# A change to a kernel

A Trainium2 kernel in raw Bass. Each change is traced through the code before it is run; then its result is given, and at the end why.

## The inputs

From the reference program:

~~~python
kernel_name = 'mk_flamingo_gated_d1_seqx_r4_1e1a6c'
~~~

The reference program's inputs, by name, type and shape:

~~~text
x: float32 [8, 256, 512]
ctx_2048: float32 [8, 256, 512]
g_xattn: float32 [1]
g_ffn: float32 [1]
L0_xattn_theta_w: float32 [128, 256]
L0_xattn_theta_b: float32 [128]
L0_xattn_phi_w: float32 [128, 256]
L0_xattn_phi_b: float32 [128]
L0_xattn_g_w: float32 [128, 256]
L0_xattn_g_b: float32 [128]
L0_xattn_ln_gamma: float32 [128, 512]
L0_xattn_ln_beta: float32 [128, 512]
L0_xattn_out_w: float32 [256, 128]
L0_xattn_out_b: float32 [256]
L0_ffn_w1: float32 [2048, 512]
L0_ffn_w2: float32 [2048, 512]
L0_ffn_w3: float32 [512, 2048]
~~~

## The kernel

This version passes the check below. Parts that the changes do not touch are left out, as marked.

~~~python
from contextlib import ExitStack
import concourse.bass as bass
from concourse import mybir
F32 = mybir.dt.float32
BF16 = mybir.dt.bfloat16
F32R = mybir.dt.float32r
ALU = mybir.AluOpType
ACT = mybir.ActivationFunctionType
AX_X = mybir.AxisListType.X
P = 128
ROUND = 1.5 * 2.0 ** 23
LN_EPS = 1e-5
RMS_EPS = 1e-6
QUANT_EPS = 1e-5
QMAX = 127.0
class Tally:
    def __init__(self, sem):
        self.sem, self.n = sem, 0
    def inc(self, ins):
        ins.then_inc(self.sem, 1)
        self.n += 1
    def wait(self, eng):
        eng.wait_ge(self.sem, self.n)
def gated_cross_attention_bitffn(nc, x, ctx_in, pack_a, pack_b, pack_c, w1t, w2t, w3t, out):
    B, D, T = x.shape
    L = pack_b.shape[1] // 4
    FF = w1t.shape[1]
    DH = D // P
    TC = T // P
    NT = B * DH
    NU = NT // 2
    KI = T // P
    KF = FF // P
    FC = FF // 512
    WCOLS = KI * FF
    WCH = WCOLS // 4
    WP = WCOLS // 8
    HF = FF // 2
# ... lines 39 to 44 left out
    with ExitStack() as ctx:
        def sb(name, shape, dt=F32):
            return ctx.enter_context(nc.sbuf_tensor(name, shape, dt))
        def ps(name, shape, dt=F32):
            return ctx.enter_context(nc.psum_tensor(name, shape, dt))
        def sem(name):
            return ctx.enter_context(nc.semaphore(name))
        stage = sb("stage", [P, 2 * WCOLS])
        wq = sb("wq", [P, 3 * WCOLS], BF16)
        x2 = sb("x2", [P, NT * T])
        c_sb = sb("c_sb", [P, 2, DH, T])
        xn = sb("xn", [P, DH, T])
        th = sb("th", [P, 2, T], F32R)
# ... lines 58 to 63 left out
        spill = nc.dram_tensor("spill", [P, TC * 3 * P], F32, kind="Internal").ap()
# ... lines 65 to 112 left out
        def turned_h(t):
            if t >= NT - 2:
                return (gs, probT)[t - (NT - 2)][:, :, :].rearrange("p a t -> p (a t)").bitcast(BF16)
            return hT[t % 2]
        xo = [stage[:, 4 * WP + k * T:4 * WP + (k + 1) * T] for k in range(2)]
        def result(t):
            return c_sb[:, 1, t - (NT - 2)] if t >= NT - 2 else xo[t % 2]
        junk = xn[:, :, :].rearrange("p h t -> p (h t)")
        banks = [ps(f"bank{n}", [P, 512]) for n in range(8)]
        b_th, b_ph, b_g, b_tx, b_st = banks[0], banks[1], banks[2], banks[3], banks[7]
        b_pt = [banks[4], banks[5]]
        def b_turn(i, c):
            return banks[2] if (i, c) == (B - 1, 2) else banks[4] if i == B - 1 and c == 3 else b_pt[c % 2]
        def first_block(i):
            return 2 if i == 1 else 1 if 2 <= i <= B - 3 else TC
        def by_blocks(i):
            return first_block(i) < TC
        def turn_no(i, c):
            return c + sum(first_block(j) for j in range(i))
        def block_no(i):
            return sum(TC - first_block(j) for j in range(i + 1))
        def turned_p(i, c):
            if c >= first_block(i):
                n = TC - first_block(i)
                return placed[:, 0:TC * n * P].rearrange("s (q k c r) -> s k q c r", q=4, k=n, c=TC)[:, c - first_block(i)]
            return c_sb[:, 0, 0] if (i, c) == (B - 1, 2) else probT[:, 0] if i == B - 1 and c == 3 else probT[:, c % 2]
        def b_sc(i, c):
            return banks[(4, 5, 6, 2)[c] if i == 0 else (0, 1, 4 if by_blocks(i - 1) else 0, 2)[c]]
        b_total = banks[6]
        def b_out(i, o):
            if i < B - 2:
                return (banks[5], banks[6])[o]
            return ((banks[2], banks[6]), (banks[6], banks[2]))[i - (B - 2)][o]
        b_dn = [banks[3], banks[7]]
        b_last = [banks[7], banks[0]]
        def b_down(t):
            return banks[6] if t == NT - 2 else b_dn[t % 2]
        pair0, pair1, pair2 = (banks[0], banks[1]), (banks[2], banks[6]), (banks[4], banks[5])
        def up_banks(n):
            if n < 8:
                return (pair0, pair2, pair0, pair2, pair0, pair1, pair2, pair0)[n]
            return (pair2, pair0, pair1)[(n - 8) % 3]
        (pa_loaded, pb_loaded, gw_loaded, pc_loaded, xa_loaded, ca_loaded, ident_made, gates_ready, xvar_ready, xrstd_ready, xn_ready, cb_made,
         xc_made, proj_done, th_ready, ph_ready, g_ready, thl_ready, phl_ready, sc_done, smax_ready, exp_done, rsum_ready,
         pnorm_ready, pT_done, pT_ready, tx_done, lmean_ready, mu_done, dev_ready, var_done, txvar_ready, txrstd_ready,
         gam_done, hn_ready, z_ready, out_done, x2_ready, wabs_done, wpart_ready, wtot_done, winv_ready, wround_done,
         wq_done) = [sem(n) for n in (
            "pa_loaded", "pb_loaded", "gw_loaded", "pc_loaded", "xa_loaded", "ca_loaded", "ident_made", "gates_ready", "xvar_ready",
            "xrstd_ready", "xn_ready", "cb_made", "xc_made", "proj_done", "th_ready", "ph_ready", "g_ready", "thl_ready",
            "phl_ready", "sc_done", "smax_ready", "exp_done", "rsum_ready", "pnorm_ready", "pT_done", "pT_ready", "tx_done",
            "lmean_ready", "mu_done", "dev_ready", "var_done", "txvar_ready", "txrstd_ready", "gam_done", "hn_ready",
            "z_ready", "out_done", "x2_ready", "wabs_done", "wpart_ready", "wtot_done", "winv_ready", "wround_done",
            "wq_done")]
        x_loaded = [sem(f"x_loaded{b}") for b in range(B)]
        c_loaded = [sem(f"c_loaded{s}") for s in range(2)]
        w_loaded = [[sem(f"w_loaded{k}{c}") for c in range(4)] for k in range(2)]
        (fvar_ready, y_ready, fr_ready, fqs_ready, xq_ready, s12_ready, up1_done, up2_done,
         sil_done, hm_done, sq_done, hms_ready, hr_ready, qs_ready, hq_ready, dn_done, xo_ready, tail_a_ready, tail_q_ready,
         last_stored) = [sem(n) for n in (
            "fvar_ready", "y_ready", "fr_ready", "fqs_ready", "xq_ready", "s12_ready",
            "up1_done", "up2_done", "sil_done", "hm_done", "sq_done", "hms_ready", "hr_ready", "qs_ready", "hq_ready",
            "dn_done", "xo_ready", "tail_a_ready", "tail_q_ready", "last_stored")]
        tail_q1_ready = sem("tail_q1_ready")
        blocks_ready, blocks_out, blocks_moved = sem("blocks_ready"), sem("blocks_out"), sem("blocks_moved")
        xT_loaded = [sem(f"xT_loaded{k}") for k in range(2)]
        hT_loaded = [[sem(f"hT_loaded{k}{h}") for h in range(2)] for k in range(2)]
        xo_free = [sem(f"xo_free{k}") for k in range(2)]
        dve_chain, pool_chain = sem("dve_chain"), sem("pool_chain")
        block = ctx.enter_context(nc.Block())
        def piece(k, p, n=1):
            at = (k % 2) * WCOLS + p * WP
            return stage[:, at:at + n * WP]
        @block.sync
        def _(sp):
            def load_x(b):
                sp.dma_start(x2[:, 2 * b * T:2 * (b + 1) * T].rearrange("p (h t) -> p h t", h=DH), x_v[b])\
                    .then_inc(x_loaded[b], 16)
            def load_c(b):
                if b >= 2:
                    sp.wait_ge(xc_made, 2 * (b - 1))
                sp.dma_start(c_sb[:, b % 2], c_v[b]).then_inc(c_loaded[b % 2], 16)
            def load_weight(k, c):
                n = w_views[k].shape[1] // 4
                if k == 2:
                    sp.wait_ge(wq_done, 2 * c + 2)
                dst = stage[:, (k % 2) * WCOLS + c * WCH:(k % 2) * WCOLS + (c + 1) * WCH]
                sp.dma_start(dst.rearrange("p (k f) -> p k f", k=n), w_views[k][:, n * c:n * (c + 1), :])\
                    .then_inc(w_loaded[k % 2][c], 16)
            def send_blocks(i):
                n = TC - first_block(i)
                sp.wait_ge(blocks_ready, block_no(i))
                if i >= 2:
                    sp.wait_ge(blocks_moved, 64 * (i - 1))
                sp.dma_start(spill[:, 0:TC * n * P], blocks[:, 0:TC * n * P]).then_inc(blocks_out, 16)
            def fetch_blocks(i):
                n = TC - first_block(i)
                sp.wait_ge(blocks_out, 16 * i)
                sp.wait_ge(tx_done, i)
                for k in range(4):
                    back = spill[:, k * n * P:(k + 1) * n * P].rearrange("(q b) r -> b q r", b=32)
                    sp.dma_start(placed[32 * k:32 * (k + 1), 0:TC * n * P].rearrange("b (q r) -> b q r", q=4), back)\
                        .then_inc(blocks_moved, 16)
            sp.dma_start(x2[:, 0:T], x_v[0][:, 0]).then_inc(xa_loaded, 16)
            sp.dma_start(c_sb[:, 0, 0], c_v[0][:, 0]).then_inc(ca_loaded, 16)
            sp.dma_start(x2[:, T:2 * T], x_v[0][:, 1]).then_inc(x_loaded[0], 16)
            sp.dma_start(c_sb[:, 0, 1], c_v[0][:, 1]).then_inc(c_loaded[0], 16)
            sp.dma_start(pb[:, 0:D], pack_b[:, 0:D]).then_inc(pb_loaded, 16)
            sp.dma_start(pb[:, D:2 * D], pack_b[:, D:2 * D]).then_inc(gw_loaded, 16)
            load_x(1)
            load_c(1)
            load_weight(0, 0)
            load_weight(0, 1)
            load_x(2)
            load_weight(0, 2)
            load_weight(0, 3)
            sp.dma_start(pc[:, :], pack_c).then_inc(pc_loaded, 16)
            load_c(2)
            load_weight(1, 0)
            load_x(3)
            load_weight(1, 1)
# ... lines 233 to 257 left out
            def turn_x(u):
                sp.wait_ge(xq_ready, u + 1)
                if u >= 2:
                    sp.wait_ge(up2_done, 8 * (u - 1))
                sp.dma_start_transpose(xT[u % 2].rearrange("p (n r) -> p n r", r=P), xq).then_inc(xT_loaded[u % 2], 16)
            def turn_h(t):
                for half in range(2):
                    if t < NT - 1:
                        sp.wait_ge(hq_ready, 2 * t + half + 1)
                    else:
                        sp.wait_ge((tail_q_ready, tail_q1_ready)[half], 1)
                    if 2 <= t < NT - 2 and half == 0:
                        sp.wait_ge(dn_done, t - 1)
                    lo, hi = half * HF, (half + 1) * HF
                    sp.dma_start_transpose(turned_h(t)[:, lo:hi].rearrange("p (n r) -> p n r", r=P), hq[t % 2][:, lo:hi])\
                        .then_inc(hT_loaded[t % 2][half], 16)
            def store(t):
                sp.wait_ge(xo_ready, t + 1)
                sp.dma_start(out_v[:, t:t + 1, :], result(t).rearrange("p (k t) -> p k t", k=1))\
                    .then_inc(xo_free[t % 2], 16)
# ... lines 278 to 294 left out
        def _(pool):
            G = nc.gpsimd
            link = Tally(pool_chain)
            G.memset(avg[:, :], 1.0 / P).then_inc(ident_made, 1)
            G.memset(ident[:, :], 0.0).then_inc(ident_made, 1)
            G.memset(neghalf[:, :], -0.5).then_inc(ident_made, 1)
            G.memset(neground[:, :], -ROUND).then_inc(ident_made, 1)
            pool.wait_ge(ident_made, 4)
            G.affine_select(out=ident[:, :], in_=ident[:, :], compare_op=ALU.not_equal, fill=1.0, base=0,
                            pattern=[[-1, P]], channel_multiplier=1).then_inc(ident_made, 1)
            def power(dst, src):
                return G.tensor_tensor(dst, src, neghalf[:, 0:src.shape[1]], ALU.pow)
            def x_root(i):
                pool.wait_ge(xvar_ready, 2 * i + 2)
                pool.wait_ge(xn_ready, 2 * i)
                link.inc(G.tensor_scalar(xve[:, :], xmv[:, :, 1], LN_EPS, 1.0, ALU.add, ALU.mult))
                link.inc(G.tensor_scalar(xneg[:, :], xmv[:, :, 0], -1.0, 1.0, ALU.mult, ALU.mult))
                link.wait(pool)
                power(xrs[:, :], xve[:, :]).then_inc(xrstd_ready, 1)
            def x_norm(b):
                pool.wait_ge(xrstd_ready, b + 2)
                pool.wait_ge(proj_done, 3 * b)
                for o in range(DH):
                    G.tensor_scalar(xn[:, o], x2[:, (2 * b + o) * T:(2 * b + o + 1) * T], xneg[:, o:o + 1], xrs[:, o:o + 1],
                                    ALU.add, ALU.mult).then_inc(xn_ready, 1)
            def x_root_first():
                for o in range(DH):
                    pool.wait_ge(xvar_ready, o + 1)
                    link.inc(G.tensor_scalar(xve[:, o:o + 1], xmv[:, o, 1:2], LN_EPS, 1.0, ALU.add, ALU.mult))
                    link.wait(pool)
                    power(xrs[:, o:o + 1], xve[:, o:o + 1]).then_inc(xrstd_ready, 1)
            def tx_root(i):
                pool.wait_ge(txvar_ready, i + 1)
                power(tsc[:, 5:6], tsc[:, 4:5]).then_inc(txrstd_ready, 1)
            def normalise(i, chunks=TC):
                pool.wait_ge(rsum_ready, i + 1)
                for c in range(2 if by_blocks(i) else chunks):
                    G.tensor_scalar(prob[:, i % 2, c], prob[:, i % 2, c], rsum[:, c:c + 1], 1.0, ALU.mult, ALU.mult)\
                        .then_inc(pnorm_ready, 1)
            def gated_context(i):
                if i < 2:
                    pool.wait_ge(gates_ready, 1)
                if i == 0:
                    pool.wait_ge(xn_ready, DH)
                pool.wait_ge(proj_done, 3 * i + 1)
                for o in range(DH):
                    at = c_sb[:, i % 2, o]
                    G.tensor_scalar(at, at, biases[:, 3 + o:4 + o], tg[:, 0:1], ALU.add, ALU.mult).then_inc(cb_made, 1)
            def weight_round(k, p):
                if p == 0:
                    pool.wait_ge(winv_ready, k + 1)
                G.tensor_scalar(piece(k, p), piece(k, p), winv[:, 0:1], ROUND, ALU.mult, ALU.add).then_inc(wround_done, 1)
            def rounds(k, lo, hi):
                for p in range(lo, hi):
                    weight_round(k, p)
            def prep_root(u):
                fmv, fsc = fmv_u[:, u % 2], fsc_u[:, u % 2]
                pool.wait_ge(fvar_ready, 2 * u + 2)
                link.inc(G.tensor_scalar(fsc[:, 0], fmv[:, :, 1], LN_EPS, 1.0, ALU.add, ALU.mult))
                link.wait(pool)
                link.inc(power(fsc[:, 1], fsc[:, 0]))
                link.wait(pool)
                link.inc(G.tensor_tensor(fsc[:, 4], fmv[:, :, 1], fsc[:, 1], ALU.mult))
                link.wait(pool)
                link.inc(G.tensor_tensor(fsc[:, 5], fsc[:, 4], fsc[:, 1], ALU.mult))
                link.wait(pool)
                link.inc(G.tensor_scalar(fsc[:, 2], fsc[:, 5], RMS_EPS, 1.0, ALU.add, ALU.mult))
                link.wait(pool)
                link.inc(power(fsc[:, 3], fsc[:, 2]))
                link.wait(pool)
                G.tensor_tensor(fsc[:, 7], fsc[:, 1], fsc[:, 3], ALU.mult).then_inc(fr_ready, 1)
            def prep_quant(u):
                y, fsc = y_sb[u % 2], fsc_u[:, u % 2]
                pool.wait_ge(fqs_ready, 2 * u + 2)
                for k in range(2):
                    link.inc(G.tensor_scalar(y[:, k], y[:, k], fsc[:, 11, k:k + 1], ROUND, ALU.mult, ALU.add))
                if u >= 1:
                    pool.wait_ge(xT_loaded[(u - 1) % 2], 16 * ((u - 1) // 2 + 1))
                link.wait(pool)
                G.tensor_scalar(xq, y[:, :, :].rearrange("p k t -> p (k t)"), -ROUND, 1.0, ALU.add, ALU.mult)\
                    .then_inc(xq_ready, 1)
            def root_h(t):
                pool.wait_ge(sq_done, 2 * t + 2)
                link.inc(G.tensor_tensor(hsc[:, 1:2], ssq[:, 0:1], ssq[:, 1:2], ALU.add))
                link.wait(pool)
                hms = G.tensor_scalar(hsc[:, 2:3], hsc[:, 1:2], 1.0 / FF, RMS_EPS, ALU.mult, ALU.add)
                hms.then_inc(hms_ready, 1)
                pool.wait_ge(hms_ready, t + 1)
                if t >= 1:
                    pool.wait_ge(qs_ready, t)
                power(hsc[:, 3:4], hsc[:, 2:3]).then_inc(hr_ready, 1)
            def root_last():
                pool.wait_ge(sq_done, 2 * NT)
                link.inc(G.tensor_tensor(hsc[:, 1:2], ssq[:, 0:1], ssq[:, 1:2], ALU.add))
                link.wait(pool)
                link.inc(G.tensor_scalar(hsc[:, 7:8], hsc[:, 1:2], 1.0 / FF, RMS_EPS, ALU.mult, ALU.add))
                link.wait(pool)
                pool.wait_ge(sq_done, 2 * NT + 1)
                G.tensor_scalar(hsc[:, 2:3], ssq[:, 2:3], 1.0 / FF, hsc[:, 7:8], ALU.mult, ALU.add).then_inc(hms_ready, 1)
                pool.wait_ge(hms_ready, NT)
                pool.wait_ge(qs_ready, NT - 1)
                power(hsc[:, 3:4], hsc[:, 2:3]).then_inc(hr_ready, 1)
            def quant_h(t):
                if t < 2:
                    pool.wait_ge(pT_done, turn_no(B - 2 + t, TC))
                pool.wait_ge(qs_ready, t + 1)
                h = h_sb[t % 2]
                for half in range(2):
                    part = h[:, half * HF:(half + 1) * HF]
                    link.inc(G.tensor_scalar(part, part, hsc[:, 5:6], ROUND, ALU.mult, ALU.add))
                for half in range(2):
                    lo, hi = half * HF, (half + 1) * HF
                    if t >= 2:
                        pool.wait_ge(hT_loaded[t % 2][half], 16 * (t // 2))
                    pool.wait_ge(pool_chain, link.n - 1 + half)
                    G.tensor_scalar(hq[t % 2][:, lo:hi], h[:, lo:hi], -ROUND, 1.0, ALU.add, ALU.mult).then_inc(hq_ready, 1)
            x_root_first()
            gated_context(0)
            x_root(1)
            for i in range(1, B):
                normalise(i - 1, TC - 1 if i == 1 else TC)
                gated_context(i)
                if i + 1 < B:
                    x_root(i + 1)
                if i == 7:
                    prep_quant(0)
                if 3 <= i <= 5:
                    rounds((i - 2) // 2, 4 * (i % 2), 4 * (i % 2) + 2)
                if i >= 2:
                    tx_root(i - 2)
                if i + 1 < B:
                    x_norm(i + 1)
                if i == 6:
                    prep_root(0)
                if i == 2:
                    rounds(0, 0, 4)
                elif 3 <= i <= 5:
                    rounds((i - 2) // 2, 4 * (i % 2) + 2, 4 * (i % 2) + 4)
                elif i == 7:
                    prep_root(1)
                    rounds(2, 0, 2)
            normalise(B - 1, 2)
            rounds(2, 2, 3)
            tx_root(B - 2)
            rounds(2, 3, 4)
            prep_quant(1)
            rounds(2, 4, 6)
            tx_root(B - 1)
            rounds(2, 6, 8)
            root_h(0)
            quant_h(0)
            prep_root(2)
            for t in range(2, NT):
                u = t // 2 + 1
                root_h(t - 1)
                quant_h(t - 1)
                if t % 2 == 0 and u < NU:
                    prep_quant(u)
                if t % 2 == 1 and u + 1 < NU:
                    prep_root(u + 1)
            root_last()
        @block.scalar
        def _(act):
            A = nc.scalar
            act.dma_start(pa[:, :], pack_a).then_inc(pa_loaded, 16)
            act.wait_ge(pa_loaded, 16)
            A.activation(tg[:, :], gates, ACT.Tanh).then_inc(gates_ready, 1)
            def weight_abs(k, p, n=2):
                act.wait_ge(w_loaded[k % 2][p // 2], 16 * (k // 2 + 1))
                at = k * WCOLS + p * WP
                column = p // 2 if k else {3: 3, 4: 4, 6: 5}[p]
                A.activation(wq[:, at:at + n * WP], piece(k, p, n), ACT.Abs, accum_out=wsum[:, k, column:column + 1])\
                    .then_inc(wabs_done, n)
            def weight_sign(k, p, n=2):
                act.wait_ge(wround_done, 8 * k + p + n)
                at = k * WCOLS + p * WP
                A.activation(wq[:, at:at + n * WP], piece(k, p, n), ACT.Sign, bias=neground[:, 0:1]).then_inc(wq_done, n)
            M, S = weight_abs, weight_sign
            weight_work = {
                0: (None,) * 3,
                1: ((M, 0, 3, 1), None, (M, 0, 4)),
                2: ((M, 0, 6), None, (M, 1, 0)),
                3: ((M, 1, 2), (M, 1, 4), (M, 1, 6)),
                4: ((S, 0, 0), (S, 0, 2), (S, 0, 4)),
                5: ((S, 0, 6), (M, 2, 0), (M, 2, 2)),
                6: ((M, 2, 4), (S, 1, 0), (M, 2, 6)),
                7: ((S, 1, 2), (S, 1, 4), (S, 1, 6)),
            }
            def slot(i, n):
                if weight_work[i][n] is not None:
                    step, *what = weight_work[i][n]
                    step(*what)
            def theta_high(i):
                act.wait_ge(proj_done, 3 * i + 1)
                A.activation(th[:, 0], b_th[:, :], ACT.Identity, bias=biases[:, 0:1]).then_inc(th_ready, 1)
            def phi_high(i):
                act.wait_ge(proj_done, 3 * i + 2)
                A.activation(ph[:, 0], b_ph[:, :], ACT.Identity, bias=biases[:, 1:2]).then_inc(ph_ready, 1)
            def g_copy(i):
                act.wait_ge(proj_done, 3 * i + 3)
                A.copy(gs[:, i % 2], b_g[:, :]).then_inc(g_ready, 1)
            def relu(i):
                act.wait_ge(hn_ready, i + 1)
                A.activation(hn[:, :], hn[:, :], ACT.Relu).then_inc(z_ready, 1)
            def p_copy(i, c):
                act.wait_ge(pT_done, turn_no(i, c) + 1)
                A.copy(turned_p(i, c), b_turn(i, c)[:, :]).then_inc(pT_ready, 1)
            def exp(i, c):
                act.wait_ge(smax_ready, 4 * i + c + 1)
                A.activation(prob[:, i % 2, c], b_sc(i, c)[:, :], ACT.Exp, bias=nmax[:, c:c + 1],
                             accum_out=esum[:, c:c + 1]).then_inc(exp_done, 1)
            def normalise(i):
                act.wait_ge(rsum_ready, i + 1)
                for c in range(2 if i else 3, TC):
                    at = prob[:, i % 2, c]
                    A.activation(at, at, ACT.Copy, scale=rsum[:, c:c + 1]).then_inc(pnorm_ready, 1)
            def center(u):
                act.wait_ge(fvar_ready, 2 * u + 2)
                if u >= 2:
                    act.wait_ge(xq_ready, u - 1)
                for k in range(2):
                    A.activation(y_sb[u % 2][:, k], x2[:, (2 * u + k) * T:(2 * u + k + 1) * T], ACT.Identity, scale=-1.0,
                                 bias=fmv_u[:, u % 2, k, 0:1]).then_inc(y_ready, 1)
            def silu(t, c):
                n, u, k = 4 * t + c, t // 2, t % 2
                if c == 0 and k == 0:
                    act.wait_ge(s12_ready, 4 * u + 4)
                if n >= 3:
                    act.wait_ge(hm_done, n - 2)
                act.wait_ge(up1_done, n + 1)
                A.activation(sil[n % 3], up_banks(n)[0][:, :], ACT.Silu, scale=s12[:, u % 2, 0, k:k + 1]).then_inc(sil_done, 1)
            def square(t, half):
                act.wait_ge(hm_done, 4 * t + 2 * half + 2)
                if half == 0 and t >= 1:
                    act.wait_ge(hms_ready, t)
                if (t, half) == (1, 1):
                    act.wait_ge(sq_done, 3)
                A.activation(junk, h_sb[t % 2][:, half * HF:(half + 1) * HF], ACT.Square,
                             accum_out=ssq[:, half:half + 1]).then_inc(sq_done, 1)
            def square_last(part):
                act.wait_ge(hm_done, 4 * (NT - 1) + 3 + part)
                lo = HF + part * 512
                A.activation(junk[:, lo - HF:lo - HF + 512], h_sb[1][:, lo:lo + 512], ACT.Square,
                             accum_out=ssq[:, 1 + part:2 + part]).then_inc(sq_done, 1)
            for i in range(B):
                theta_high(i)
# ... lines 541 to 597 left out
            for t in range(2, NT):
# ... lines 599 to 605 left out
                if t < NT - 1:
                    square(t, 1)
                else:
                    square_last(0)
                    square_last(1)
                if t % 2 == 1 and u < NU:
                    center(u)
            act.wait_ge(tail_a_ready, 1)
            act.wait_ge(hT_loaded[1][0], 16 * (NU - 1))
            A.activation(hq[1][:, 0:HF], h_sb[1][:, 0:HF], ACT.Identity, bias=neground[:, 0:1]).then_inc(tail_q_ready, 1)
            act.wait_ge(xo_ready, NT + 1)
            act.dma_start(out_v[:, NT - 1, T // 2:T], result(NT - 1)[:, T // 2:T]).then_inc(last_stored, 16)
        @block.vector
        def _(dve):
            V = nc.vector
            link = Tally(dve_chain)
            def x_tile(t):
                return x2[:, t * T:(t + 1) * T]
            def x_stats(b, o):
                if b == 0:
# ... lines 626 to 633 left out
                if o == DH - 1:
                    link.wait(dve)
                    dve.wait_ge(xn_ready, 2 * b)
                    for k in range(DH):
                        V.bn_aggr(xmv[:, k], xst[:, k]).then_inc(xvar_ready, 1)
            def x_norm(b):
                dve.wait_ge(xvar_ready, 2 * b + 2)
                if b >= 1:
                    dve.wait_ge(xrstd_ready, b + 2)
                    dve.wait_ge(proj_done, 3 * b)
                for o in range(DH):
                    if b == 0:
                        dve.wait_ge(xrstd_ready, o + 1)
                    V.tensor_scalar(xn[:, o], x_tile(2 * b + o), xmv[:, o, 0:1], xrs[:, o:o + 1], ALU.subtract, ALU.mult)\
                        .then_inc(xn_ready, 1)
            def residual(b):
                for o in range(DH):
                    if b >= 2:
                        dve.wait_ge(xn_ready, 2 * b + 2)
                    dve.wait_ge(cb_made, 2 * b + o + 1)
                    V.tensor_tensor(x_tile(2 * b + o), c_sb[:, b % 2, o], x_tile(2 * b + o), ALU.add).then_inc(xc_made, 1)
            def low_part(i, dst, bank, column, high_ready, low_ready):
                dve.wait_ge(high_ready, i + 1)
                V.scalar_tensor_tensor(dst[:, 1], bank[:, :], biases[:, column:column + 1], dst[:, 0],
                                       ALU.add, ALU.subtract).then_inc(low_ready, 1)
            def row_max(i, c):
                dve.wait_ge(sc_done, 4 * i + c + 1)
                V.tensor_reduce(nmax[:, c:c + 1], b_sc(i, c)[:, :], AX_X, ALU.max, negate=True).then_inc(smax_ready, 1)
            def sum_inverse(i):
                dve.wait_ge(exp_done, 4 * i + 4)
                if i >= 1:
                    dve.wait_ge(pnorm_ready, 4 * i)
                V.reciprocal(rsum[:, :], esum[:, :]).then_inc(rsum_ready, 1)
            def turn_blocks(i, c):
                n = TC - first_block(i)
                if c == first_block(i):
                    dve.wait_ge(pnorm_ready, 4 * i + 4)
                    if i >= 2:
                        dve.wait_ge(blocks_out, 16 * (i - 1))
                V.transpose(blocks[:, 0:TC * n * P].rearrange("p (s k c r) -> p k c s r", s=4, k=n, c=TC)[:, c - first_block(i)],
                            prob[:, i % 2, :, c * P:(c + 1) * P].rearrange("p c (s r) -> p c s r", r=32))\
                    .then_inc(blocks_ready, 1)
            def tx_mean(i):
                dve.wait_ge(tx_done, i + 1)
                link.inc(V.bn_stats(tst[:, :], b_tx[:, :]))
                link.wait(dve)
                link.inc(V.bn_aggr(tmv[:, :], tst[:, :]))
                link.wait(dve)
                V.tensor_scalar(tsc[:, 0:1], tmv[:, 0:1], biases[:, 2:3], None, ALU.add).then_inc(lmean_ready, 1)
            def tx_dev(i):
                dve.wait_ge(mu_done, i + 1)
                dve.wait_ge(lmean_ready, i + 1)
                link.inc(V.tensor_scalar(tsc[:, 2:3], b_st[:, 0:1], tsc[:, 0:1], None, ALU.subtract))
                link.inc(V.tensor_scalar(tsc[:, 1:2], b_st[:, 0:1], -1.0, biases[:, 2:3], ALU.mult, ALU.add))
                dve.wait_ge(dve_chain, link.n - 1)
                V.tensor_scalar(tsc[:, 3:4], tsc[:, 2:3], tsc[:, 2:3], tmv[:, 1:2], ALU.mult, ALU.add).then_inc(dev_ready, 1)
            def tx_var(i):
                dve.wait_ge(var_done, i + 1)
                V.tensor_scalar(tsc[:, 4:5], b_st[:, 1:2], LN_EPS, None, ALU.add).then_inc(txvar_ready, 1)
            def tx_gamma(i):
                if i >= 1:
                    dve.wait_ge(out_done, 2 * i)
                link.wait(dve)
                V.scalar_tensor_tensor(hn[:, :], b_tx[:, :], tsc[:, 1:2], gam[:, :], ALU.add, ALU.mult).then_inc(gam_done, 1)
            def tx_norm(i):
                dve.wait_ge(txrstd_ready, i + 1)
                dve.wait_ge(gam_done, i + 1)
                V.scalar_tensor_tensor(hn[:, :], hn[:, :], tsc[:, 5:6], bet[:, :], ALU.mult, ALU.add).then_inc(hn_ready, 1)
            def add_out(i, o):
                dve.wait_ge(out_done, 2 * i + o + 1)
                dve.wait_ge(xc_made, 2 * i + o + 1)
                V.scalar_tensor_tensor(x_tile(2 * i + o), b_out(i, o)[:, :], tg[:, 0:1], x_tile(2 * i + o), ALU.mult, ALU.add)\
                    .then_inc(x2_ready, 1)
            def weight_abs(p):
                dve.wait_ge(w_loaded[0][p // 2], 16)
                link.inc(V.tensor_reduce(wsum[:, 0, p:p + 1], piece(0, p), AX_X, ALU.add, apply_absolute_value=True))
            def weight_part(k):
                dve.wait_ge(wabs_done, 8 * k + 5)
                link.wait(dve)
                V.tensor_reduce(wpart[:, :], wsum[:, k, 0:4 if k else 6], AX_X, ALU.add).then_inc(wpart_ready, 1)
            def weight_scale(k):
                dve.wait_ge(wtot_done, k + 1)
                link.inc(V.tensor_scalar(wmt[:, :], b_total[:, 4:5], 1.0 / WCOLS, QUANT_EPS, ALU.mult, ALU.max))
                link.wait(dve)
                if k >= 1:
                    dve.wait_ge(wround_done, 8 * k)
                V.reciprocal(winv[:, :], wmt[:, :]).then_inc(winv_ready, 1)
                link.inc(V.tensor_scalar(fk[:, k:k + 1], wmt[:, :], 1.0 / QMAX, tg[:, 1:2] if k == 2 else -1.0, ALU.mult, ALU.mult))
            def row_stats(u, k):
                dve.wait_ge(x2_ready, 2 * u + k + 1)
                link.inc(V.bn_stats(fst_u[:, u % 2, k], x_tile(2 * u + k)))
            def prep_mean(u):
                link.wait(dve)
                for k in range(2):
                    V.bn_aggr(fmv_u[:, u % 2, k], fst_u[:, u % 2, k]).then_inc(fvar_ready, 1)
            def prep_max(u, k):
                dve.wait_ge(y_ready, 2 * u + 1 + k)
                link.inc(V.tensor_reduce(fsc_u[:, u % 2, 6, k:k + 1], y_sb[u % 2][:, k], AX_X, ALU.max,
                                         apply_absolute_value=True))
            def prep_scale(u):
                fsc = fsc_u[:, u % 2]
                dve.wait_ge(fr_ready, u + 1)
                link.wait(dve)
                for k in range(2):
                    link.inc(V.tensor_scalar(fsc[:, 9, k:k + 1], fsc[:, 6, k:k + 1], fsc[:, 7, k:k + 1], QUANT_EPS,
                                             ALU.mult, ALU.max))
                link.wait(dve)
                link.inc(V.reciprocal(fsc[:, 10], fsc[:, 9]))
                link.wait(dve)
                for k in range(2):
# ... lines 744 to 749 left out
            def hmul(t, c):
                n, u, k = 4 * t + c, t // 2, t % 2
                dve.wait_ge(up2_done, n + 1)
                dve.wait_ge(sil_done, n + 1)
                if c == 0 and k == 0:
                    dve.wait_ge(s12_ready, 4 * u + 4)
                if c == 0 and t >= 2:
                    dve.wait_ge(hq_ready, 2 * (t - 1))
                V.scalar_tensor_tensor(h_sb[k][:, c * 512:(c + 1) * 512], up_banks(n)[1][:, :], s12[:, u % 2, 1, k:k + 1],
                                       sil[n % 3], ALU.mult, ALU.mult).then_inc(hm_done, 1)
            def absmax(t, half):
                dve.wait_ge(hm_done, 4 * t + 2 * half + 2)
                link.inc(V.tensor_reduce(m2[:, half:half + 1], h_sb[t % 2][:, half * HF:(half + 1) * HF], AX_X, ALU.max,
                                         apply_absolute_value=True))
            def absmax_last(part):
                dve.wait_ge(hm_done, 4 * (NT - 1) + 3 + part)
                lo = HF + part * 512
                link.inc(V.tensor_reduce(m2[:, 1 + part:2 + part], h_sb[1][:, lo:lo + 512], AX_X, ALU.max,
                                         apply_absolute_value=True))
                link.wait(dve)
                if part == 0:
                    link.inc(V.tensor_scalar(hsc[:, 8:9], m2[:, 0:1], m2[:, 1:2], None, ALU.max))
                else:
                    link.inc(V.tensor_scalar(hsc[:, 0:1], m2[:, 2:3], hsc[:, 8:9], None, ALU.max))
            def hidden_max(t):
                link.wait(dve)
                link.inc(V.tensor_scalar(hsc[:, 0:1], m2[:, 0:1], m2[:, 1:2], None, ALU.max))
            def hidden_scale(t):
                dve.wait_ge(hr_ready, t + 1)
                link.wait(dve)
                link.inc(V.tensor_scalar(hsc[:, 4:5], hsc[:, 0:1], hsc[:, 3:4], QUANT_EPS, ALU.mult, ALU.max))
                link.wait(dve)
                link.inc(V.reciprocal(hsc[:, 6:7], hsc[:, 4:5]))
                link.inc(V.tensor_scalar(dq[:, t % 4:t % 4 + 1], hsc[:, 4:5], fk[:, 2:3], None, ALU.mult))
                dve.wait_ge(dve_chain, link.n - 1)
                V.scalar_tensor_tensor(hsc[:, 5:6], hsc[:, 6:7], QMAX, hsc[:, 3:4], ALU.mult, ALU.mult).then_inc(qs_ready, 1)
            def down(t):
                dve.wait_ge(dn_done, t + 1)
                if 2 <= t < NT - 2:
                    dve.wait_ge(xo_free[t % 2], 16 * (t // 2))
                V.scalar_tensor_tensor(result(t), b_down(t)[:, :], dq[:, t % 4:t % 4 + 1], x_tile(t), ALU.mult, ALU.add)\
                    .then_inc(xo_ready, 1)
            def first_steps(i):
# ... lines 793 to 795 left out
                    x_stats(2, 0)
                low_part(i, th, b_th, 0, th_ready, thl_ready)
                if i == 0:
                    x_stats(1, 0)
                    low_part(0, ph, b_ph, 1, ph_ready, phl_ready)
                x_stats(i + 1, 1)
                if i == 1:
                    low_part(1, ph, b_ph, 1, ph_ready, phl_ready)
                    weight_abs(0)
                row_max(i, 0)
                if i == 0:
                    x_norm(1)
                else:
                    residual(1)
                row_max(i, 1)
                if i == 1:
                    weight_abs(1)
                row_max(i, 2)
                row_max(i, 3)
                if i == 0:
                    residual(0)
                else:
                    weight_abs(2)
            def third_step():
                dve.wait_ge(gates_ready, 1)
                dve.wait_ge(pc_loaded, 16)
                sum_inverse(1)
                tx_mean(0)
                x_stats(3, 0)
                low_part(2, th, b_th, 0, th_ready, thl_ready)
                for c in range(first_block(1), TC):
                    turn_blocks(1, c)
                low_part(2, ph, b_ph, 1, ph_ready, phl_ready)
                x_stats(3, 1)
                tx_dev(0)
                tx_gamma(0)
                weight_part(0)
                row_max(2, 0)
                tx_var(0)
                residual(2)
                row_max(2, 1)
                weight_scale(0)
                tx_norm(0)
                row_max(2, 2)
                row_max(2, 3)
            def later_step(i):
                weight = {4: 1, 7: 2}.get(i)
                if i + 1 < B:
                    x_stats(i + 1, 0)
                    x_stats(i + 1, 1)
                sum_inverse(i - 1)
                low_part(i, th, b_th, 0, th_ready, thl_ready)
                if i == 4:
                    row_stats(0, 0)
                elif i == 5:
                    row_stats(0, 1)
                    prep_mean(0)
                elif i == 6:
                    row_stats(1, 0)
                elif i == 7:
                    row_stats(1, 1)
                    prep_mean(1)
                for c in range(first_block(i - 1), TC):
                    turn_blocks(i - 1, c)
                low_part(i, ph, b_ph, 1, ph_ready, phl_ready)
                if weight is not None:
                    weight_scale(weight)
                tx_mean(i - 2)
                add_out(i - 3, 0)
                if i == 7:
                    prep_max(0, 0)
                    prep_max(0, 1)
                    prep_scale(0)
                tx_dev(i - 2)
                tx_gamma(i - 2)
                add_out(i - 3, 1)
                row_max(i, 0)
                tx_var(i - 2)
                residual(i)
                row_max(i, 1)
                tx_norm(i - 2)
                row_max(i, 2)
                row_max(i, 3)
                if i in (3, 6):
                    weight_part({3: 1, 6: 2}[i])
            for o in range(DH):
                x_stats(0, o)
            x_norm(0)
            for i in range(B):
                if i < 2:
                    first_steps(i)
                elif i == 2:
                    third_step()
                else:
                    later_step(i)
            sum_inverse(B - 1)
            tx_mean(B - 2)
            add_out(B - 3, 0)
            tx_dev(B - 2)
            tx_gamma(B - 2)
            add_out(B - 3, 1)
            tx_var(B - 2)
            prep_max(1, 0)
            prep_max(1, 1)
            tx_norm(B - 2)
            prep_scale(1)
            hmul(0, 0)
            tx_mean(B - 1)
            row_stats(2, 0)
            row_stats(2, 1)
            prep_mean(2)
            hmul(0, 1)
            add_out(B - 2, 0)
            tx_dev(B - 1)
            hmul(0, 2)
            add_out(B - 2, 1)
            tx_gamma(B - 1)
            tx_var(B - 1)
# ... lines 914 to 930 left out
            for t in range(2, NT):
# ... lines 932 to 951 left out
                if t == NT - 1:
                    absmax_last(0)
                    hmul(t, 3)
                    absmax_last(1)
                else:
                    hmul(t, 3)
                    absmax(t, 1)
# ... lines 959 to 965 left out
            link.wait(dve)
            V.tensor_scalar(hq[1][:, HF:], h[:, HF:], -ROUND, 1.0, ALU.add, ALU.mult).then_inc(tail_q1_ready, 1)
            down(NT - 4)
            down(NT - 3)
# ... lines 970 to 976 left out
        def _(pe):
            mm, tr = nc.tensor.matmul, nc.tensor.transpose
            def theta(i):
                if i == 0:
                    pe.wait_ge(pa_loaded, 16)
                elif i == 1:
                    pe.wait_ge(thl_ready, 1)
                else:
                    pe.wait_ge(exp_done, 4 * i - 3 if by_blocks(i - 2) else 4 * i - 1)
                if i >= 1:
                    pe.wait_ge(c_loaded[i % 2], 16 * (i // 2 + 1))
                for h in range(DH):
                    if i == 0:
                        pe.wait_ge((ca_loaded, c_loaded[0])[h], 16)
                    last = mm(b_th[:, :], theta_w[:, h], c_sb[:, i % 2, h], start=h == 0, stop=h == DH - 1)
                last.then_inc(proj_done, 1)
            def phi(i):
                if i == 0:
                    pe.wait_ge(pb_loaded, 16)
                elif i == 1:
                    pe.wait_ge(phl_ready, 1)
                elif by_blocks(i - 2):
                    pe.wait_ge(exp_done, 4 * i - 2)
                for h in range(DH):
                    if i == 0 or h == 0:
                        pe.wait_ge(xn_ready, h + 1 if i == 0 else 2 * i + 2)
                    last = mm(b_ph[:, :], phi_w[:, h], xn[:, h], start=h == 0, stop=h == DH - 1)
                last.then_inc(proj_done, 1)
            def g(i):
                if i == 0:
                    pe.wait_ge(gw_loaded, 16)
                else:
                    pe.wait_ge(exp_done, 4 * i)
                for c in range(TC):
                    for h in range(DH):
                        last = mm(b_g[:, c * P:(c + 1) * P], xn[:, h, c * P:(c + 1) * P], g_w[:, h],
                                  start=h == 0, stop=h == DH - 1)
                last.then_inc(proj_done, 1)
            def scores(i, c):
                if c == 0:
                    pe.wait_ge(thl_ready, i + 1)
                    pe.wait_ge(phl_ready, i + 1)
                elif c == 2 and i >= 1 and not by_blocks(i - 1):
                    pe.wait_ge(exp_done, 4 * i + 1)
                elif c == 3:
                    pe.wait_ge(g_ready, i + 1)
                for n, (a, b) in enumerate(((0, 0), (0, 1), (1, 0))):
                    last = mm(b_sc(i, c)[:, :], th[:, a, c * P:(c + 1) * P], ph[:, b], start=n == 0, stop=n == 2)
                last.then_inc(sc_done, 1)
            def turn_p(i, c):
# ... lines 1027 to 1030 left out
                if (i, c) == (B - 1, 2):
                    pe.wait_ge(exp_done, 4 * B)
                elif turn_no(i, c) >= 2:
                    pe.wait_ge(pT_ready, turn_no(i, c) - 1 if (i, c) != (B - 1, 3) else turn_no(i, 1))
                if c == 1 and i >= 2:
                    pe.wait_ge(x2_ready, 2 * (i - 2) + 1)
# ... lines 1037 to 1039 left out
            def values(i, c):
                if c >= first_block(i):
                    pe.wait_ge(blocks_moved, 64 * i)
                else:
                    pe.wait_ge(pT_ready, turn_no(i, c) + 1)
                if c == 0 and i >= 1:
# ... lines 1046 to 1052 left out
            def out_proj(i, o):
                if i == 0:
                    pe.wait_ge(*((pc_loaded, 16), (winv_ready, 1))[o])
                if (i, o) in ((1, 1), (4, 1)):
                    pe.wait_ge(winv_ready, 2 if i == 1 else 3)
                if i == B - 1 and o == 0:
                    pe.wait_ge(hm_done, 6)
                if o == 0 and i == B - 2:
                    pe.wait_ge(exp_done, 4 * B)
                elif i >= 1 and (o, i) != (1, B - 1):
                    pe.wait_ge(x2_ready, 2 * i if o == 1 or i == B - 1 else 2 * i - 1)
                if o == 0:
                    pe.wait_ge(z_ready, i + 1)
                mm(b_out(i, o)[:, :], out_w[:, o * P:(o + 1) * P], hn[:, :], start=True, stop=True).then_inc(out_done, 1)
            def mean_mm(i):
                pe.wait_ge(lmean_ready, i + 1)
                if i >= 1:
                    pe.wait_ge(txvar_ready, i)
                mm(b_st[:, 0:1], avg[:, :], tsc[:, 0:1], start=True, stop=True).then_inc(mu_done, 1)
            def var_mm(i):
                pe.wait_ge(dev_ready, i + 1)
                mm(b_st[:, 1:2], avg[:, :], tsc[:, 3:4], start=True, stop=True).then_inc(var_done, 1)
            def weight_total(k, i):
                pe.wait_ge(wpart_ready, k + 1)
                if i >= 4:
                    pe.wait_ge(x2_ready, 2 * (i - 3))
                mm(b_total[:, 4:5], avg[:, :], wpart[:, :], start=True, stop=True).then_inc(wtot_done, 1)
            def up(t, c):
                n = 4 * t + c
                if n == 0:
                    pe.wait_ge(exp_done, 4 * B - 1)
                    pe.wait_ge(wq_done, 16)
                elif n == 1:
                    pe.wait_ge(pT_ready, turn_no(B - 1, TC))
                elif n == 5:
                    pe.wait_ge(exp_done, 4 * B)
                    pe.wait_ge(x2_ready, 2 * (B - 1))
                elif n == 10:
                    pe.wait_ge(x2_ready, 2 * B)
                else:
                    pe.wait_ge(hm_done, {2: 1, 3: 2, 4: 3, 6: 4, 7: 5, 8: 7, 9: 8}.get(n, n - 2))
                if c == 0 and t % 2 == 0:
# ... lines 1095 to 1102 left out
            def down(t):
                if t == 0:
                    pe.wait_ge(gam_done, B)
                    pe.wait_ge(wq_done, 24)
                elif t == 1:
                    pe.wait_ge(txvar_ready, B)
                elif t == NT - 2:
                    pe.wait_ge(hm_done, 4 * NT)
                else:
                    pe.wait_ge(xo_ready, t - 1)
                for q in range(KF):
# ... lines 1114 to 1120 left out
            def down_last():
                pe.wait_ge(xo_ready, NT - 2)
                pe.wait_ge(hm_done, 4 * NT)
                for half in range(2):
                    pe.wait_ge(hT_loaded[1][half], 16 * NU)
                    for part, bank in enumerate(b_last):
                        for q in range(half * KF // 2, (half + 1) * KF // 2):
                            at = 2 * WCOLS + q * T + part * T // 2
                            last = mm(bank[:, 0:T // 2], turned_h(NT - 1)[:, q * P:(q + 1) * P], wq[:, at:at + T // 2],
                                      start=q == 0, stop=q == KF - 1)
                        if half == 1:
                            last.then_inc(dn_done, 1)
# ... lines 1133 to 1135 left out
            for i in range(B):
# ... lines 1137 to 1163 left out
                if whole:
                    turn_p(i - 1, 2)
                    values(i - 1, 1)
                elif i >= 1:
                    values(i - 1, 0)
                scores(i, 2)
                if whole:
                    turn_p(i - 1, 3)
                    values(i - 1, 2)
                elif i >= 1 and first_block(i - 1) > 1:
                    values(i - 1, 1)
                scores(i, 3)
# ... lines 1176 to 1211 left out
def kernel(**inputs):
# ... lines 1213 to 1216 left out
    def by_row(w):
        return np.transpose(np.asarray(w).reshape(P, -1, P), (2, 1, 0)).reshape(P, -1)
# ... lines 1219 to 1231 left out
    args = [nc.dram_tensor(f"{name}_dram", a.shape, mybir.dt.from_np(a.dtype), kind="ExternalInput").ap()
            for name, a in arrays.items()]
    out = nc.dram_tensor("out_dram", arrays["x"].shape, F32, kind="ExternalOutput").ap()
# ... lines 1235 to 1238 left out
~~~

## The check

Each version is built for the chip and then run in the instruction-level simulator with its race detector on. The run must end, and the outputs must be finite and agree with the reference within bounds. A version can fail by a data race, a semaphore race, a deadlock, NaN or inf, wrong values, a read of memory that it has not written, or a refusal by the build. The simulator fills memory that was never written with NaN and refuses most reads of bytes that still belong to an earlier tile.

## Change 1, to the kernel above

~~~diff
--- before.py
+++ after.py
@@ -172,7 +172,7 @@
             "fvar_ready", "y_ready", "fr_ready", "fqs_ready", "xq_ready", "s12_ready",
             "up1_done", "up2_done", "sil_done", "hm_done", "sq_done", "hms_ready", "hr_ready", "qs_ready", "hq_ready",
             "dn_done", "xo_ready", "tail_a_ready", "tail_q_ready", "last_stored")]
-        tail_q1_ready = sem("tail_q1_ready")
+        tail_q1_ready, xd_made = sem("tail_q1_ready"), sem("xd_made")
         blocks_ready, blocks_out, blocks_moved = sem("blocks_ready"), sem("blocks_out"), sem("blocks_moved")
         xT_loaded = [sem(f"xT_loaded{k}") for k in range(2)]
         hT_loaded = [[sem(f"hT_loaded{k}{h}") for h in range(2)] for k in range(2)]
@@ -188,8 +188,10 @@
                 sp.dma_start(x2[:, 2 * b * T:2 * (b + 1) * T].rearrange("p (h t) -> p h t", h=DH), x_v[b])\
                     .then_inc(x_loaded[b], 16)
             def load_c(b):
-                if b >= 2:
+                if 2 <= b < 4:
                     sp.wait_ge(xc_made, 2 * (b - 1))
+                elif b >= 2:
+                    sp.wait_ge(xd_made, 16 * (b - 3))
                 sp.dma_start(c_sb[:, b % 2], c_v[b]).then_inc(c_loaded[b % 2], 16)
             def load_weight(k, c):
                 n = w_views[k].shape[1] // 4
@@ -331,6 +333,11 @@
                 for c in range(2 if by_blocks(i) else chunks):
                     G.tensor_scalar(prob[:, i % 2, c], prob[:, i % 2, c], rsum[:, c:c + 1], 1.0, ALU.mult, ALU.mult)\
                         .then_inc(pnorm_ready, 1)
+            def add_context(b):
+                pool.wait_ge(xn_ready, 2 * b + 2)
+                pool.wait_ge(cb_made, 2 * b + 2)
+                pool.dma_start(x2[:, 2 * b * T:2 * (b + 1) * T].rearrange("p (h t) -> p h t", h=DH), c_sb[:, b % 2],
+                               accum_op=ALU.add).then_inc(xd_made, 16)
             def gated_context(i):
                 if i < 2:
                     pool.wait_ge(gates_ready, 1)
@@ -414,6 +421,8 @@
             for i in range(1, B):
                 normalise(i - 1, TC - 1 if i == 1 else TC)
                 gated_context(i)
+                if i >= 2:
+                    add_context(i)
                 if i + 1 < B:
                     x_root(i + 1)
                 if i == 7:
@@ -701,7 +710,10 @@
                 V.scalar_tensor_tensor(hn[:, :], hn[:, :], tsc[:, 5:6], bet[:, :], ALU.mult, ALU.add).then_inc(hn_ready, 1)
             def add_out(i, o):
                 dve.wait_ge(out_done, 2 * i + o + 1)
-                dve.wait_ge(xc_made, 2 * i + o + 1)
+                if i < 2:
+                    dve.wait_ge(xc_made, 2 * i + o + 1)
+                else:
+                    dve.wait_ge(xd_made, 16 * (i - 2 + 1))
                 V.scalar_tensor_tensor(x_tile(2 * i + o), b_out(i, o)[:, :], tg[:, 0:1], x_tile(2 * i + o), ALU.mult, ALU.add)\
                     .then_inc(x2_ready, 1)
             def weight_abs(p):
@@ -832,7 +844,6 @@
                 weight_part(0)
                 row_max(2, 0)
                 tx_var(0)
-                residual(2)
                 row_max(2, 1)
                 weight_scale(0)
                 tx_norm(0)
@@ -871,7 +882,6 @@
                 add_out(i - 3, 1)
                 row_max(i, 0)
                 tx_var(i - 2)
-                residual(i)
                 row_max(i, 1)
                 tx_norm(i - 2)
                 row_max(i, 2)
~~~

### Trace

1. The diff, hunk by hunk.
 - Semaphore hunk: adds one semaphore, `xd_made`.
 - `load_c`: b = 2, 3 still wait on `xc_made`; b >= 4 waits on `xd_made >= 16*(b-3)` before refilling `c_sb[:, b % 2]`.
 - `add_context(b)`: new GpSimd DMA with `accum_op=ALU.add`, source `c_sb[:, b % 2]`, destination two tiles of `x2`, `xd_made` += 16.
 - Pool loop: issues it for i = 2..B-1, straight after `gated_context(i)`.
 - `add_out`: for i >= 2 waits on `xd_made >= 16*(i-1)` in place of `xc_made`.
 - `third_step` and `later_step`: `residual(2)` and `residual(i)` are removed.

2. Is the new operand legal? Both sides are F32 in SBUF with 128 partitions in dim 0, and the shapes are [P, DH, T] on each side. `weight_work` has keys 0..7 and `prep_root(0)` runs at i == 6, so B = 8; `slice(2b..)` and `fmv[k]` for k in 0..1 fit DH = 2. The Trainium skill's DMA page allows accumulation only on the GpSimd path, and that is the issuer. Each destination element is named once. Legality closes.

3. Are the inputs of the DMA ready? The c tile is written by `gated_context(b)`, which increments `cb_made` twice per b; the DMA waits for 2b+2. Other readers of the raw x tile are `x_stats(b, o)` and `x_norm(b)`. `xn_ready >= 2b+2` follows the norm, and the norm follows the statistics through `xvar_ready` and `xrstd_ready`. For b = 2 the values are 6 and 6; for b = 7 they are 16 and 16. The read side at issue closes.

4. Counts. `xc_made` now ends at 4, from residuals 0 and 1. `load_c(2)` waits for 2, `load_c(3)` for 4, and `add_out(0..1)` for at most 4. `xd_made` reaches 16*6 = 96. `load_c(4)` waits for 16, `load_c(7)` for 64, `add_out(7)` for 96. The printed waits are all reachable. Lines left out could hold another `xc_made` wait; none is assumed.

5. Can a cycle form? `add_context(2)` needs c tile 2, whose load waits on residual 0. `load_c(4)` needs DMA 2, and DMA 2 needs nothing of slot 4. `add_context(4)` needs tile 4, which follows DMA 2. No cycle appears in the printed lines.

6. Which increments can meet `xd_made >= 16` in `load_c(4)`? The intended one is DMA 2. Is DMA 3 held until DMA 2 has landed? Pool issues DMA 2 and runs on through `x_root(3)`, `tx_root(0)`, `x_norm(3)`, `rounds(0, 0, 4)`, `normalise(2)` and `gated_context(3)`. None of these waits on `xd_made`. `add_context(3)` waits for `xn_ready` 8 and `cb_made` 8. The latter needs `proj_done` 10, so `theta(3)`, so `load_c(3)`, whose wait is `xc_made` 4 from residuals 0 and 1. No link in that chain waits for DMA 2.

7. Might the SP wait itself order them, if `load_c(4)` stood before something DMA 3 needs? DMA 3 needs tile 3 of c and, through DVE's `x_stats(4, ...)` ahead of `sum_inverse(2)`, `x_loaded[4]`. The SP lines after `load_weight(1, 1)` are left out, so the place of `load_x(4)` is not shown. The printed part issues each x load before the c load of the same index, for b = 1, 2 and 3.

8. A middle trip does not depend on that much. Take `load_c(5)`, which waits for 32, meaning DMAs 2 and 3. DMA 4 needs c tile 4, whose load waited for 16, so at best DMA 2 has landed. Nothing printed makes DMA 4 wait for DMA 3; DMA 2 plus DMA 4 also gives 32. The same holds for `add_out(3)`, waiting for 32, where DMAs 4 and 5 can already be counting. The Trainium skill's DMA page warns of exactly this: two DMAs in flight that share one semaphore can fill each other's count, and the same queue gives no completion order.

9. Does another DMA semaphore here show the same pattern and so close the question? `x_loaded` is one per b, `c_loaded` one per slot with the next load behind the use of the last, and `blocks_moved` is waited on only at whole groups of 64 with the next send behind it. `xd_made` has neither protection. The suspicion stands: waits at 16 and 32 can be met by different increments.

10. The removed `residual` also ordered the c tile's last read. In the tail, `turned_p(B-1, 2)` is `c_sb[:, 0, 0]`, written on ACT by `p_copy(7, 2)`. Slot 0 was last read by DMA 6. Formerly PE's wait `exp_done >= 4 * B` in `turn_p(7, 2)` followed `row_max(7, 3)`, behind `residual(6)` in DVE order.

11. Which wait now covers DMA 6, count 80? `load_c(7)` stops at 64. `add_out(5)` waits for 64. Only `add_out(6)` waits for 80, and DVE reaches it after `hmul(0, 1)`. That needs `up(0, 1)`, which waits for `pT_ready >= turn_no(B-1, TC)`, after `p_copy(7, 2)`. So the write comes before the only wait for DMA 6: a second fault, an unordered read and write of `c_sb[:, 0, 0]`.

12. The result tiles `c_sb[:, 1]` are written by `down(6+)` for t >= NT-2, after `add_out(7)` with its wait for 96. That is the full total of all six DMAs, so it closes.

13. Ranking. Two faults remain: shared increments on `xd_made` from the third and fourth steps on, and the uncovered read of `c_sb[:, 0]` in the tail. The first is met much earlier, and its waits are ambiguous wherever DMAs i and i+1 have no completion link. The forecast is a semaphore race on `xd_made`; if the detector took the Pool queue's DMAs as ordered, the data race in the tail would remain.

Verdict before the run: it fails with a semaphore race (chance of passing: 6 in 100).

### Result

The version failed with a semaphore race.

~~~text
SemaphoreRace: Pool (I-353) increments semaphore 183:xd_made from 16 to 32 and is not ordered after SP (I-85)'s wait for it >= 16, which can be met by Pool (I-327) (incremented it to 16) and also by this update: on hardware the wait may pass after either.
~~~

## Trying a fix

Steps 6 and 8 found it: Pool I-327 is DMA 2, I-353 is DMA 3, and SP I-85 is `load_c(4)` waiting for 16. A semaphore per `c_sb` slot counts only linked DMAs. Step 11's uncovered read also needs PE to wait for DMA 6.

~~~diff
--- before.py
+++ after.py
@@ -173,5 +173,5 @@
             "up1_done", "up2_done", "sil_done", "hm_done", "sq_done", "hms_ready", "hr_ready", "qs_ready", "hq_ready",
             "dn_done", "xo_ready", "tail_a_ready", "tail_q_ready", "last_stored")]
-        tail_q1_ready, xd_made = sem("tail_q1_ready"), sem("xd_made")
+        tail_q1_ready, xd_made = sem("tail_q1_ready"), [sem(f"xd_made{s}") for s in range(2)]
         blocks_ready, blocks_out, blocks_moved = sem("blocks_ready"), sem("blocks_out"), sem("blocks_moved")
         xT_loaded = [sem(f"xT_loaded{k}") for k in range(2)]
@@ -192,5 +192,5 @@
                     sp.wait_ge(xc_made, 2 * (b - 1))
                 elif b >= 2:
-                    sp.wait_ge(xd_made, 16 * (b - 3))
+                    sp.wait_ge(xd_made[b % 2], 16 * (b // 2 - 1))
                 sp.dma_start(c_sb[:, b % 2], c_v[b]).then_inc(c_loaded[b % 2], 16)
             def load_weight(k, c):
@@ -338,5 +338,5 @@
                 pool.wait_ge(cb_made, 2 * b + 2)
                 pool.dma_start(x2[:, 2 * b * T:2 * (b + 1) * T].rearrange("p (h t) -> p h t", h=DH), c_sb[:, b % 2],
-                               accum_op=ALU.add).then_inc(xd_made, 16)
+                               accum_op=ALU.add).then_inc(xd_made[b % 2], 16)
             def gated_context(i):
                 if i < 2:
@@ -714,5 +714,5 @@
                     dve.wait_ge(xc_made, 2 * i + o + 1)
                 else:
-                    dve.wait_ge(xd_made, 16 * (i - 2 + 1))
+                    dve.wait_ge(xd_made[i % 2], 16 * (i // 2))
                 V.scalar_tensor_tensor(x_tile(2 * i + o), b_out(i, o)[:, :], tg[:, 0:1], x_tile(2 * i + o), ALU.mult, ALU.add)\
                     .then_inc(x2_ready, 1)
@@ -1040,4 +1040,5 @@
                     pe.wait_ge(pnorm_ready, 4 * i + 4)
                 if (i, c) == (B - 1, 2):
+                    pe.wait_ge(xd_made[0], 16 * ((B - 2) // 2))
                     pe.wait_ge(exp_done, 4 * B)
                 elif turn_no(i, c) >= 2:
~~~

DMA b brings its slot's count to 16 * (b // 2). DMA b+2 follows `load_c(b + 2)`, which waits for DMA b, so no later increment can stand in for a counted one. PE waits for 48 on slot 0 before the turn whose copy overwrites `c_sb[:, 0, 0]`. All counts are reachable, and one semaphore is added. The risk is an alias or an ordering in the left-out lines that `residual` used to cover. Chance of passing: 83 in 100.

The patched version passed the check.

The pass confirms the per-slot counts and PE's wait together. No run tested either hunk alone, so the tail read is not proven by one, and the patched version was not run on a chip. The patch cures the fault and keeps the DMAs. PE's wait also holds its own later work behind DMA 6. The same wait in `p_copy`, before the `A.copy`, would hold ACT instead.

## Why change 1 failed

Among DMAs that each add 16, an increment beyond a wait's count is safe only when it is ordered after the wait or after the increments that the wait counted. On a chip, the Trainium skill's DMA page has each engine post its own +1, so two DMAs in flight can fill each other's count: slot 0 may be overwritten mid-read, or `x2` read too early (not run). Before the change, DVE's own instructions raised `xc_made`, in one engine's order.

The trace in hindsight. The forecast was right; step 6 decided it, and step 8 added the page's rule on a shared semaphore.

Step 7 is loose in "for b = 1, 2 and 3": `load_c(3)` is not among the printed calls. The order still holds for b = 3, since the printed SP calls reach `load_x(3)` with no `load_c(3)` before it. Step 11 is loose in "the only wait for DMA 6": the wait of `add_out(7)` for 96 covers DMA 6 too, but it comes later still. Step 12 is false in "`down(6+)`": NT is 16, so the tiles are `result(14)` and `result(15)`. Its conclusion holds, since `up` at n = 10 waits for `x2_ready` 16.

The result settles step 7's doubt about the unprinted SP lines: they do not order DMA 3. The tail race of steps 10 and 11 was not reported by any run, but its reasoning recounts correctly, and the patched version orders that read before the write.

To carry over. When a series of DMAs counts on one semaphore, check for each intermediate wait whether every increment that it does not count is ordered after the wait, or after the increments that it counts. Check too which later writes of the source buffer relied on the removed reads' place in engine order.
